# A change to a kernel

A Trainium2 kernel in raw Bass. Each change is traced through the code before it is run; then its result is given, and at the end why.

## The inputs

From the reference program:

~~~python
kernel_name = 'mk_gnn_resnorm_d1_gnn_r8_b1df4f'
_drawn_inputs = setup_inputs
def setup_inputs(seed: int=0):
    np.random.seed(seed)
    _w = jnp.asarray
    def _rec_inputs():
        import jax
        import jax.numpy as jnp
        _gk = jax.random.key(seed)
        x = -0.0005121 + 1.001 * jax.random.normal(jax.random.fold_in(_gk, 1), (6250, 64), jnp.float32)
        src = jax.random.randint(jax.random.fold_in(_gk, 2), (200000,), 0, 6250, jnp.int32)
        dst = jnp.minimum((6250 * jax.random.uniform(jax.random.fold_in(_gk, 3), (200000,)) ** 2.0).astype(jnp.int32), 49999)
        _o = jnp.argsort(dst, stable=True)
        src = src[_o]
        dst = dst[_o]
        edge_attr_64 = -6.74381e-05 + 0.999835 * jax.random.normal(jax.random.fold_in(_gk, 11), (200000, 64), jnp.float32)
        return (x, src, dst, edge_attr_64)
    x, src, dst, edge_attr_64 = _rec_inputs()
    def _L0_gnn_setup():
        import jax, jax.numpy as jnp
        import numpy as np
        N_NODES = 6250
        N_EDGES = 156250
        D_NODE = 64
        D_EDGE = 64
        M_OUT = 64
        U_OUT = 64
        key = jax.random.key(seed)
        k1, k2, k3, k4, k5, k6 = jax.random.split(key, 6)
        H = jax.random.normal(k1, (N_NODES, D_NODE), dtype=jnp.float32)
        Xe = jax.random.normal(k2, (N_EDGES, D_EDGE), dtype=jnp.float32)
        id_Xe = jax.random.randint(k3, (2, N_EDGES), 0, N_NODES, dtype=jnp.int64)
        M_W = jax.random.normal(k4, (M_OUT, D_NODE + D_EDGE), dtype=jnp.float32) * 0.05
        M_b = jnp.zeros((M_OUT,), dtype=jnp.float32)
        U_W = jax.random.normal(k5, (U_OUT, D_NODE + M_OUT), dtype=jnp.float32) * 0.05
        U_b = jnp.zeros((U_OUT,), dtype=jnp.float32)
        return {'H': H, 'Xe': Xe, 'id_Xe': id_Xe, 'M_W': M_W, 'M_b': M_b, 'U_W': U_W, 'U_b': U_b}
    _L0_gnn_all = _L0_gnn_setup()
    _L0_gnn_in = {k: v for k, v in _L0_gnn_all.items() if k in ('M_W', 'M_b', 'U_W', 'U_b')}
    del _L0_gnn_all
    return {'x': x, 'src': src, 'dst': dst, 'edge_attr_64': edge_attr_64, 'L0_gnn_M_W': _L0_gnn_in['M_W'], 'L0_gnn_M_b': _L0_gnn_in['M_b'], 'L0_gnn_U_W': _L0_gnn_in['U_W'], 'L0_gnn_U_b': _L0_gnn_in['U_b']}
def setup_inputs(seed=0):
    import zlib
    import numpy as np
    out = dict(_drawn_inputs(seed))
    spreads = {'L0_gnn_M_b': (0.0, 0.1), 'L0_gnn_U_b': (0.0, 0.1)}
    factors = {}
    for name, (base, spread) in spreads.items():
        noise = np.random.default_rng([zlib.crc32(name.encode()), seed]).standard_normal(out[name].shape)
        drawn = base * np.exp(spread * noise) if base else spread * noise
        out[name] = jnp.asarray(drawn.astype(out[name].dtype))
    for name, factor in factors.items():
        out[name] = (out[name] * factor).astype(out[name].dtype)
    return out
~~~

## The kernel

This version passes the check below. Parts that the changes do not touch are left out, as marked.

~~~python
import numpy as np
import concourse.bass as bass
from concourse import mybir
from contextlib import ExitStack
def gnn_residual_layernorm_kernel(
    nc: bass.Bass,
    x: bass.AP,
    src: bass.AP,
    dst: bass.AP,
    edge_attr: bass.AP,
    M_W: bass.AP,
    M_b: bass.AP,
    U_W: bass.AP,
    U_b: bass.AP,
    out: bass.AP,
):
    fp32 = mybir.dt.float32
    bf16 = mybir.dt.bfloat16
    i32 = mybir.dt.int32
    ALU = mybir.AluOpType
    ACT = mybir.ActivationFunctionType
    AX = mybir.AxisListType
    P = 128
    N, D = x.shape
    NE = src.shape[0]
    TILES = 8
    PAIRS = TILES // 2
    CHUNK = TILES * P
    NC = NE // CHUNK
    TAIL = NE - NC * CHUNK
    TW = TAIL // P
    TP = TAIL - TW * P
    TT = TW + 1
    TQ = -(-TT // 2)
    SLOTS = 3
    PT = TILES - 1
    PE_EDGES = PT * P
    ROUNDS = NC // SLOTS
    W = 128
    NW = -(-N // W)
    NFULL = N // W
    NLAST = N - NFULL * W
    MISS = 8192.0
    assert N <= MISS and P == 128
    PARTS = [(0, 17), (17, 33), (33, NW)]
    FB = 8
    XB = 4
    X_FIRST = NFULL // 2 // FB * FB
    EPS = 1e-5
    FIRST_PICKED = 2
    def gathered_by(r):
        if isinstance(r, int) and r < FIRST_PICKED:
            return (r + 1) * 16 * TILES
        return r * (16 * PT) + 16 * (FIRST_PICKED * TILES - (FIRST_PICKED - 1) * PT)
    def loaded_by(r):
        if isinstance(r, int) and r < FIRST_PICKED:
            return (r + 1) * 16
        return r * 32 - (FIRST_PICKED - 2) * 16
    NB = NC - P
    assert NC % SLOTS == 0 and 0 < TP and TT <= TILES and 0 < NB < P
    def whole_chunks(edge_values):
        return edge_values[0:NC * CHUNK].rearrange("(c p j) -> c p j", p=P, j=TILES)
    def chunk_parts(edge_values):
        rows = edge_values[0:NC * CHUNK].rearrange("(c e) -> c e", e=CHUNK)
        return (rows[:, 0:PE_EDGES].rearrange("c (p j) -> c p j", p=P),
                rows[:, PE_EDGES:CHUNK].rearrange("c (p j) -> c p j", p=P))
# ... lines 67 to 75 left out
    def tail_parts(edge_rows):
        return (edge_rows[T0:T1].rearrange("(p j) -> p j", p=P),
                edge_rows[T1:NE].rearrange("(p j) -> p j", p=TP))
    edge_tail = (edge_attr[T0:T1, :].rearrange("(p j) d -> p (j d)", p=P), edge_attr[T1:NE, :])
    dst_rows = dst[0:NC * CHUNK].rearrange("(c n) -> c n", n=CHUNK)
    dst_tail_row = dst[NC * CHUNK:NE].rearrange("(c n) -> c n", c=1)
    x_blocks = x[0:NFULL * W, :].rearrange("(b p) d -> p b d", p=W)
    out_blocks = out[0:NFULL * W, :].rearrange("(b p) d -> p b d", p=W)
    ctx = ExitStack()
    with ctx:
        def sb(name, shape, dt=fp32):
            return ctx.enter_context(nc.sbuf_tensor(name, shape, dt))
        def pb(name):
            return ctx.enter_context(nc.psum_tensor(name, [P, 512], fp32))
        Y_rows = nc.dram_tensor("Y_rows", [N, D], fp32, kind="Internal").ap()
        Y_blocks = Y_rows[0:NFULL * W, :].rearrange("(b p) d -> p b d", p=W)
        def sem(name):
            return ctx.enter_context(nc.semaphore(name))
        def sems(name):
            return [sem(f"{name}{u}") for u in range(SLOTS)]
# ... lines 96 to 108 left out
        dst_last = sb("dst_last", [P, TT], i32)
        edges = [sb(f"edges{u}", [P, TILES * D]) for u in range(SLOTS)]
        edges_T = [sb(f"edges_T{u}", [P, PAIRS * P]) for u in range(SLOTS)]
        messages = [sb(f"messages{u}", [P, TILES * D]) for u in range(SLOTS)]
        onehot = [sb(f"onehot{u}", [P, TILES, W]) for u in range(SLOTS)]
        XZ = sb("XZ", [P, NW * W + W])
        xb = sb("xb", [P, NW, D])
        Y_hm = sb("Y_hm", [P, NW, 2 * D], bf16)
        Y_l = sb("Y_l", [P, NW, D], bf16)
        block_start = sb("block_start", [P, NW, P], bf16)
        node_i = sb("node_i", [P, 1], i32)
        node = sb("node", [P, 1])
        ident = sb("ident", [P, P])
        count = sb("count", [P, W], i32)
        window_start = sb("window_start", [P, NW])
        window_start_i = sb("window_start_i", [P, NW], i32)
# ... lines 125 to 127 left out
        w_gathered = sb("w_gathered", [P, 2 * D])
        ident_stack = sb("ident_stack", [P, D])
        w_edges = sb("w_edges", [P, 2 * D])
        w_update = sb("w_update", [P, D])
        m_bias = sb("m_bias", [P, 1, D])
        u_bias = sb("u_bias", [D, 1])
        dst_check = sb("dst_check", [P, 2, CHUNK], i32)
        dst_check_last = sb("dst_check_last", [1, TAIL], i32)
        least = sb("least", [P, 3])
        most = sb("most", [P, 3])
        span = sb("span", [P, 3])
        base_row = sb("base_row", [1, 2 * P])
        base_i = sb("base_i", [1, 2 * P], i32)
        base = sb("base", [P, 2 * P])
        widest = sb("widest", [1, 1])
        spread = sb("spread", [1, 1], i32)
        Y = sb("Y", [P, NW, D])
        h = Y
        sq = sb("sq", [P, NW, D])
        update_T = [sb(f"update_T{k}", [D, XB * W]) for k in range(SLOTS)]
        total = sb("total", [P, NW])
        mean = sb("mean", [P, NW])
        var = sb("var", [P, NW])
        std = sb("std", [P, NW])
        eps_col = sb("eps_col", [P, 1])
        p_edges_T = pb("p_edges_T")
        p_base = pb("p_base")
        p_Y = [p_edges_T, p_base]
        p_messages = [pb(f"p_messages{u}") for u in range(SLOTS)]
# ... lines 157 to 166 left out
        s_ident = sem("s_ident")
        s_iota = sem("s_iota")
        s_cleared = sem("s_cleared")
        s_w_loaded = sem("s_w_loaded")
        s_bias_loaded = sem("s_bias_loaded")
        s_x_loaded = sem("s_x_loaded")
        s_x_rest_loaded = sem("s_x_rest_loaded")
        s_check_loaded = sem("s_check_loaded")
        s_last_cleared = sem("s_last_cleared")
        s_src_last_loaded = sem("s_src_last_loaded")
        s_dst_last_loaded = sem("s_dst_last_loaded")
        s_w_T = sem("s_w_T")
        s_w_ready = sem("s_w_ready")
        s_x_T = sem("s_x_T")
        s_x_copied = sem("s_x_copied")
        s_least = sem("s_least")
        s_least_T = sem("s_least_T")
        s_base_row = sem("s_base_row")
        s_base_spread = sem("s_base_spread")
        s_base = sem("s_base")
        s_base_copied = sem("s_base_copied")
        s_dve = sem("s_dve")
# ... lines 189 to 209 left out
        s_block_start = sem("s_block_start")
        s_Y_rest = sem("s_Y_rest")
        s_Y_summed = sem("s_Y_summed")
        s_Y = sem("s_Y")
# ... lines 214 to 227 left out
        groups = [(b, min(b + FB, NW)) for b in range(0, NW, FB)]
        stores = sum((min(b1, NFULL) > b0) + (b1 > NFULL) for b0, b1 in groups)
        x_groups = [(b, min(b + XB, NW)) for b in range(0, NW, XB)]
        block = ctx.enter_context(nc.Block())
        @block.sync
        def _(sp):
            def load_src(chunk, u, picked=False):
                if picked:
                    sp.dma_start(srcs[u][:, 0:PT], src_parts[0][chunk]).then_inc(s_src_loaded[u], 16)
                else:
                    sp.dma_start(srcs[u][:, :], src_whole[chunk]).then_inc(s_src_loaded[u], 16)
            def load_dst(chunk, u, picked=False):
                if picked:
                    sp.dma_start(dsts[u][:, 0:PT], dst_parts[0][chunk]).then_inc(s_dst_loaded[u], 16)
                    sp.dma_start(dsts[u][:, PT:TILES], dst_parts[1][chunk]).then_inc(s_dst_loaded[u], 16)
                else:
                    sp.dma_start(dsts[u][:, :], dst_whole[chunk]).then_inc(s_dst_loaded[u], 16)
            def load_edges(chunk, u, picked=False):
                if picked:
                    sp.dma_start(edges[u][:, 0:PT * D], edge_parts[0][chunk]).then_inc(s_edges_loaded[u], 16)
                    sp.dma_start(edges[u][:, PT * D:TILES * D],
                                 edge_parts[1][chunk]).then_inc(s_edges_loaded[u], 16)
                else:
                    sp.dma_start(edges[u][:, :], edge_whole[chunk]).then_inc(s_edges_loaded[u], 16)
            def load_round_src(r):
                sp.dma_start(src_all[:, :, :], src_rounds[r].unsqueeze(0)
                             .to_broadcast([P, SLOTS, P])).then_inc(s_round_src, 16)
            for u in range(SLOTS):
                load_src(u, u)
            sp.dma_start(m_stage[:, :, :, :], M_W.rearrange("o (h d) -> o h d", h=2).unsqueeze(2)
                         .to_broadcast([D, 2, 2, D])).then_inc(s_w_loaded, 16)
            sp.dma_start(u_stage[:, :], U_W).then_inc(s_w_loaded, 16)
            sp.dma_start(m_bias[:, 0, :], M_b.rearrange("(a d) -> a d", a=1)
                         .to_broadcast([P, D])).then_inc(s_bias_loaded, 16)
            sp.dma_start(u_bias[:, :], U_b.rearrange("(d a) -> d a", a=1)).then_inc(s_bias_loaded, 16)
            for u in range(SLOTS):
                load_edges(u, u)
                load_dst(u, u)
            load_round_src(FIRST_PICKED)
            sp.wait_ge(s_last_cleared, 1)
            for tail, last, loaded in ((tail_parts(src), src_last, s_src_last_loaded),
                                       (tail_parts(dst), dst_last, s_dst_last_loaded)):
                sp.dma_start(last[:, 0:TW], tail[0]).then_inc(loaded, 16)
                sp.dma_start(last[0:TP, TW:TT], tail[1]).then_inc(loaded, 16)
            for g, (b0, b1) in enumerate(groups):
                sp.wait_ge(s_Y, g + 1)
                full = min(b1, NFULL)
                if full > b0:
                    sp.dma_start(Y_blocks[:, b0:full, :], Y[:, b0:full, :]).then_inc(s_Y_stored, 16)
                if b1 > NFULL:
                    sp.dma_start(Y_rows[NFULL * W:N, :], Y[0:NLAST, NFULL, :]).then_inc(s_Y_stored, 16)
            def load_chunk(r, u):
                chunk = r * SLOTS + u
                picked = not (isinstance(r, int) and r < FIRST_PICKED)
                sp.wait_ge(s_gathered[u], gathered_by(r - 1))
                load_src(chunk, u, picked)
                sp.wait_ge(s_edges_T, chunk - (SLOTS - 1))
                load_edges(chunk, u, picked)
                sp.wait_ge(s_chunk_added, chunk - (SLOTS - 1))
                load_dst(chunk, u, picked)
# ... lines 288 to 309 left out
        def _(pool):
            nc.gpsimd.memset(ident[:, :], 0.0).then_inc(s_ident, 1)
            pool.wait_ge(s_ident, 1)
            nc.gpsimd.affine_select(out=ident[:, :], in_=ident[:, :], compare_op=ALU.not_equal, fill=1.0,
                                    base=0, pattern=[[-1, P]], channel_multiplier=1).then_inc(s_ident, 1)
            nc.gpsimd.iota(count[:, :], pattern=[[1, W]], base=0, channel_multiplier=0)
            nc.gpsimd.iota(window_start_i[:, :], pattern=[[W, NW]], base=0,
                           channel_multiplier=0)
            nc.gpsimd.iota(node_i[:, :], pattern=[[1, 1]], base=0, channel_multiplier=1).then_inc(s_iota, 1)
            def gather(u, index, tiles=TILES, last_parts=P, rows=gathered, table=Y_rows):
                for j in range(tiles):
                    parts = last_parts if j == tiles - 1 else P
                    nc.gpsimd.indirect_dma_start(
                        out=rows[u][0:parts, j * D:(j + 1) * D], out_offset=None, in_=table,
                        in_offset=bass.IndirectOffsetOnAxis(ap=index[0:parts, j:j + 1], axis=0),
                    ).then_inc(s_gathered[u], 16)
            for u in range(SLOTS):
                pool.wait_ge(s_src_loaded[u], 16)
                gather(u, srcs[u], rows=x_rows, table=x[:, :])
            pool.wait_ge(s_Y_stored, 16 * stores)
            for u in range(SLOTS):
                pool.wait_ge(s_src_loaded[u], 2 * 16)
                gather(u, srcs[u])
            with pool.Fori(FIRST_PICKED, ROUNDS) as r:
                for u in range(SLOTS):
                    pool.wait_ge(s_src_loaded[u], (r + 1) * 16)
                    pool.wait_ge(s_rows_added, r * SLOTS + (u - SLOTS + 1))
                    pool.sem_inc(s_slot_taken, 1)
                    gather(u, srcs[u], PT)
            pool.wait_ge(s_src_last_loaded, 2 * 16)
            pool.wait_ge(s_rows_added, NC - SLOTS + 1)
            gather(0, src_last, TT, TP)
            def apply_to_rows(g, values, op, done):
                b0, b1 = groups[g]
                nc.gpsimd.tensor_tensor(h[:, b0:b1, :], h[:, b0:b1, :],
                                        values[:, b0:b1].unsqueeze(2).to_broadcast([P, b1 - b0, D]),
                                        op).then_inc(done, 1)
            for g in range(len(groups) + 2):
                if g < len(groups):
                    pool.wait_ge(s_mean, g + 1)
                    apply_to_rows(g, mean, ALU.add, s_centered)
                if g >= 2:
                    pool.wait_ge(s_scale, g - 1)
                    apply_to_rows(g - 2, std, ALU.mult, s_normed)
        @block.scalar
        def _(act):
            act.dma_start(xb[:, 0:X_FIRST, :], x_blocks[:, 0:X_FIRST, :]).then_inc(s_x_loaded, 16)
            act.dma_start(dst_check[:, 0, :], dst_rows[0:P, :]).then_inc(s_check_loaded, 16)
            act.dma_start(dst_check[0:NB, 1, :], dst_rows[P:NC, :]).then_inc(s_check_loaded, 16)
            act.dma_start(dst_check_last[:, :], dst_tail_row).then_inc(s_check_loaded, 16)
            act.dma_start(xb[:, X_FIRST:NFULL, :], x_blocks[:, X_FIRST:NFULL, :]).then_inc(s_x_rest_loaded, 16)
            act.wait_ge(s_cleared, 1)
            act.dma_start(xb[0:NLAST, NFULL, :], x[NFULL * W:N, :]).then_inc(s_x_rest_loaded, 16)
            def copy_part(target, source):
                nc.scalar.copy(target, source).then_inc(s_Y_split, 1)
            def copy_first(g):
                b0, b1 = groups[g]
                act.wait_ge(s_Y, g + 1)
                copy_part(Y_hm[:, b0:b1, 0:D], Y[:, b0:b1, :])
            act.wait_ge(s_iota, 1)
            for g, (b0, b1) in enumerate(groups):
                for k in range(g * FB // XB, min((g + 1) * FB // XB, len(x_groups))):
                    c0, c1 = x_groups[k]
                    act.wait_ge(s_x_T, k + 1)
                    nc.scalar.copy(XZ[0:D, c0 * W:c1 * W],
                                   p_messages[k % SLOTS][0:D, 0:(c1 - c0) * W]).then_inc(s_x_copied, 1)
                nc.scalar.copy(block_start[:, b0:b1, :], window_start_i[:, b0:b1].unsqueeze(2)
                               .to_broadcast([P, b1 - b0, P])).then_inc(s_block_start, 1)
                if g >= 2:
                    copy_first(g - 2)
            for g in range(len(groups) - 2, len(groups)):
                copy_first(g)
            def copy_edges_T(chunk, u, pairs=PAIRS):
                act.wait_ge(s_edges_T, chunk + 1)
                nc.scalar.copy(edges_T[u][:, 0:pairs * P], p_edges_T[:, 0:pairs * P]).then_inc(s_edges_T_copied, 1)
            def rectify(chunk, u, pairs=PAIRS):
                act.wait_ge(s_rows_added, chunk + 1)
                nc.scalar.activation(messages[u][:, 0:pairs * P], p_messages[u][:, 0:pairs * P],
                                     ACT.Relu).then_inc(s_messages, 1)
            copy_edges_T(0, 0)
            def chunk_steps(r, u):
                chunk = r * SLOTS + u
                copy_edges_T(chunk + 1, (u + 1) % SLOTS)
                rectify(chunk, u)
# ... lines 394 to 398 left out
            for u in range(SLOTS):
                copy_edges_T(u + 1, (u + 1) % SLOTS)
                act.wait_ge(s_x_rows_T, u + 1)
                nc.scalar.copy(x_rows_T[:, :], p_x_rows_T[:, 0:PAIRS * P]).then_inc(s_x_rows_T_copied, 1)
                for rest, part, source in parts[u:u + 1] + (parts[SLOTS:] if u == SLOTS - 1 else []):
                    act.wait_ge(s_Y_rest, rest)
                    copy_part(part, source)
                rectify(u, u)
            with act.Fori(1, ROUNDS - 1) as r:
                for u in range(SLOTS):
                    chunk_steps(r, u)
                act.wait_ge(s_picked, r)
                nc.scalar.copy(picked_hm[:, :], p_picked_hm[:, 0:SLOTS * P])
                nc.scalar.copy(picked_l[:, :], p_picked_l[:, 0:SLOTS * P]).then_inc(s_picked_copied, 1)
            for u in range(SLOTS):
                chunk_steps(ROUNDS - 1, u)
            rectify(NC, 0, TQ)
            act.wait_ge(s_bias_loaded, 2 * 16)
            def relu_update(k):
                b0, b1 = x_groups[k]
                if k >= SLOTS:
                    act.wait_ge(s_update, k - SLOTS + 1)
                act.wait_ge(s_update_T, k + 1)
                nc.scalar.activation(update_T[k % SLOTS][:, 0:(b1 - b0) * W],
                                     p_update_T[k % SLOTS][0:D, 0:(b1 - b0) * W],
                                     ACT.Relu, bias=u_bias[:, 0:1]).then_inc(s_update_relu, 1)
            def square(g):
                b0, b1 = groups[g]
                act.wait_ge(s_centered, g + 1)
                nc.scalar.activation(sq[:, b0:b1, :], h[:, b0:b1, :], ACT.Square).then_inc(s_squared, 1)
            def root(g):
                b0, b1 = groups[g]
                act.wait_ge(s_var, g + 1)
                nc.scalar.activation(std[:, b0:b1], var[:, b0:b1], ACT.Sqrt, bias=eps_col[:, 0:1],
                                     scale=1.0 / D).then_inc(s_std, 1)
# ... lines 434 to 441 left out
        def _(dve):
            chain = [0]
            def link(ins):
                chain[0] += 1
                ins.then_inc(s_dve, 1)
                dve.wait_ge(s_dve, chain[0])
            nc.vector.memset(xb[:, NFULL, :], 0.0).then_inc(s_cleared, 1)
            nc.vector.memset(dst_last[:, :], -1).then_inc(s_last_cleared, 1)
            nc.vector.memset(ones[:, :], 1.0)
            nc.vector.memset(eps_col[:, :], EPS)
            nc.vector.memset(w_gathered[:, :], 0.0)
            link(nc.vector.memset(w_edges[:, :], 0.0))
            dve.wait_ge(s_iota, 1)
            nc.vector.tensor_copy(p_count, count[:, :])
            nc.vector.tensor_copy(node[:, :], node_i[:, :])
            nc.vector.tensor_copy(window_start[:, :], window_start_i[:, :])
            dve.wait_ge(s_w_T, 1)
            nc.vector.tensor_copy(w_gathered[0:D, 0:D], p_setup[0:D, 0:D])
            nc.vector.tensor_copy(w_gathered[D:P, D:2 * D], p_setup[D:P, 0:D])
# ... lines 461 to 463 left out
            for half in range(2):
                nc.vector.tensor_copy(ident_stack[half * D:(half + 1) * D, :],
                                      ident[half * D:(half + 1) * D, half * D:(half + 1) * D])
            def check_dst(k, n, rows):
                nc.vector.tensor_reduce(least[0:n, k:k + 1], rows, AX.X, ALU.min)
                link(nc.vector.tensor_reduce(most[0:n, k:k + 1], rows, AX.X, ALU.max))
                return nc.vector.tensor_tensor(span[0:n, k:k + 1], most[0:n, k:k + 1], least[0:n, k:k + 1],
                                               ALU.subtract)
            def first_rest(g):
                b0, b1 = groups[g]
                dve.wait_ge(s_Y_split, g + 1)
                nc.vector.tensor_tensor(sq[:, b0:b1, :], Y[:, b0:b1, :], Y_hm[:, b0:b1, 0:D],
                                        ALU.subtract).then_inc(s_Y_rest, 1)
            def second_rest(half, part):
                dve.wait_ge(s_Y_split, part)
                nc.vector.tensor_tensor(sq[:, half, :], sq[:, half, :], Y_hm[:, half, D:2 * D],
                                        ALU.subtract).then_inc(s_Y_rest, 1)
            dve.wait_ge(s_bias_loaded, 2 * 16)
            for g, (b0, b1) in enumerate(groups):
                dve.wait_ge(s_Y_summed, g + 1)
                nc.vector.tensor_tensor(Y[:, b0:b1, :],
                                        p_Y[g % 2][:, 0:(b1 - b0) * D].rearrange("p (b d) -> p b d", d=D),
                                        m_bias[:, :, :].to_broadcast([P, b1 - b0, D]), ALU.add).then_inc(s_Y, 1)
                if g == 0:
                    dve.wait_ge(s_check_loaded, 3 * 16)
                    check_dst(0, P, dst_check[:, 0, :])
                elif g == 1:
                    check_dst(1, NB, dst_check[0:NB, 1, :])
                elif g == 2:
                    check_dst(2, 1, dst_check_last[:, :]).then_inc(s_least, 1)
                    nc.vector.memset(XZ[D:P, :], 0.0)
                else:
                    first_rest(g - 3)
            dve.wait_ge(s_least_T, 1)
            nc.vector.tensor_copy(base_row[:, 0:NC], p_setup[0:1, 0:NC])
            nc.vector.tensor_copy(base_row[:, NC:NC + 1], least[0:1, 2:3]).then_inc(s_base_row, 1)
            nc.vector.tensor_copy(base_i[:, 0:NC], p_setup[0:1, 0:NC])
            nc.vector.tensor_copy(base_i[:, NC:NC + 1], least[0:1, 2:3])
            link(nc.vector.reduce_max(widest[:, :], p_setup[0:1, 2 * P:2 * P + NC], AX.X))
            link(nc.vector.tensor_tensor(widest[:, :], widest[:, :], span[0:1, 2:3], ALU.max))
            nc.vector.tensor_scalar(spread[:, :], widest[:, :], float(W), None, ALU.is_ge).then_inc(s_base, 1)
            dve.wait_ge(s_base_spread, 1)
            nc.vector.tensor_copy(base[:, 0:NC + 1], p_base[:, 0:NC + 1]).then_inc(s_base_copied, 1)
            dve.wait_ge(s_base_copied, 1)
            dve.wait_ge(s_base, 1)
            for g in range(len(groups) - 3, len(groups)):
                first_rest(g)
            dve.wait_ge(s_block_start, len(groups))
            count_b = p_count.unsqueeze(1).to_broadcast([P, TILES, W])
            def compare(u, start, nodes, tiles):
                nc.vector.scalar_tensor_tensor(
                    out=onehot[u][:, 0:tiles, :], in0=count_b[:, 0:tiles, :], scalar=start,
                    in1=nodes[:, :].unsqueeze(2).to_broadcast([P, tiles, W]),
                    op0=ALU.add, op1=ALU.is_equal).then_inc(s_onehot, 1)
# ... lines 518 to 533 left out
            def compare_src(k):
                b0, b1 = PARTS[k]
                for u in range(SLOTS):
                    match = src_match.bitcast(bf16)[:, u * P:(u + 1) * P]
                    last = nc.vector.tensor_tensor(onehot_src[k][:, :, u, :],
                                                   match.unsqueeze(1).to_broadcast([P, b1 - b0, P]),
                                                   block_start[:, b0:b1, :], ALU.is_equal)
                last.then_inc(s_onehot_src, 1)
            def pick(r, u):
                if u == 0:
                    match_src(r)
                compare_src(u)
            def add_m_bias(chunk, u):
                dve.wait_ge(s_summed, chunk + 1)
                sums = p_messages[u][:, :].rearrange("p (t d) -> p t d", d=D)
                nc.vector.tensor_tensor(sums, sums, m_bias[:, :, :].to_broadcast([P, TILES, D]),
                                        ALU.add).then_inc(s_rows_added, 1)
            def add_rows(chunk, u, gathered_count, tiles):
                dve.wait_ge(s_summed, chunk + 1)
                dve.wait_ge(s_gathered[u], gathered_count)
                sums = p_messages[u][:, 0:tiles * D]
                nc.vector.tensor_tensor(sums, sums, gathered[u][:, 0:tiles * D],
                                        ALU.add).then_inc(s_rows_added, 1)
            def one_window(chunk, u, nodes, loaded, loaded_count, tiles=TILES, following=None):
                start = dve.value_load(base_i[0:1, bass.ds(chunk, 1)], min_val=0, max_val=N - 1)
                dve.wait_ge(s_window, chunk + 1)
                columns = XZ[D:P, bass.ds(start, W)]
                nc.vector.tensor_tensor(columns, columns, p_windows[u],
                                        ALU.add).then_inc(s_chunk_added, 1)
                if following is not None:
                    first_compare(chunk + 1, *following)
            def first_compare(chunk, u, nodes, loaded, loaded_count, tiles=TILES):
                dve.wait_ge(loaded, loaded_count)
                compare(u, base[:, bass.ds(chunk, 1)], nodes, tiles)
            def all_windows(chunk, u, nodes, loaded, loaded_count, tiles=TILES, following=None):
                with dve.Fori(0, NW) as w:
                    dve.wait_ge(loaded, loaded_count)
                    compare(u, window_start[:, bass.ds(w, 1)], nodes, tiles)
                    dve.wait_ge(s_window, chunk * NW + w + 1)
                    columns = XZ[D:P, bass.ds(w * W, W)]
                    nc.vector.tensor_tensor(columns, columns, p_windows[u],
                                            ALU.add).then_inc(s_window_added, 1)
                dve.wait_ge(s_window_added, (chunk + 1) * NW)
                dve.sem_inc(s_chunk_added, 1)
            def chunks(windows):
                last_chunk = (0, dst_last, s_dst_last_loaded, 2 * 16, TT)
                def nodes_of(r, u):
                    return (u, dsts[u], s_dst_loaded[u], loaded_by(r))
                def following(r, u):
                    return nodes_of(r + (u == SLOTS - 1), (u + 1) % SLOTS)
                def round_steps(r, tiles, more=True):
                    for u in range(SLOTS):
                        add_rows(r * SLOTS + u, u, gathered_by(r), tiles)
                        if u < SLOTS - 1:
                            pick(r, u + 1)
                        elif more:
                            pick(r + 1, 0)
                        windows(r * SLOTS + u, *nodes_of(r, u), following=following(r, u))
                if windows is one_window:
                    first_compare(0, *nodes_of(0, 0))
                for u in range(SLOTS):
                    add_m_bias(u, u)
                    if u == SLOTS - 1:
                        pick(1, 0)
                    windows(u, *nodes_of(0, u), following=following(0, u))
                    if u < 2:
                        second_rest((slice(0, X_FIRST), slice(X_FIRST, NW))[u], len(groups) + 1 + u)
                round_steps(1, TILES)
                with dve.Fori(FIRST_PICKED, ROUNDS - 2) as r:
                    round_steps(r, PT)
                round_steps(ROUNDS - 2, PT, more=False)
                for u in range(SLOTS):
                    add_rows(NC - SLOTS + u, u, gathered_by(ROUNDS - 1), PT)
                    windows(NC - SLOTS + u, *nodes_of(ROUNDS - 1, u),
                            following=last_chunk if u == SLOTS - 1 else following(ROUNDS - 1, u))
                add_rows(NC, 0, gathered_by(ROUNDS - 1) + TT * 16, TT)
                windows(NC, *last_chunk)
# ... lines 611 to 615 left out
            def add_x(g):
                b0, b1 = groups[g]
                hg = h[:, b0:b1, :]
                dve.wait_ge(s_update, min((g + 1) * FB // XB, len(x_groups)))
                nc.vector.tensor_tensor(hg, p_update[g % 2][:, 0:(b1 - b0) * D].rearrange("p (b d) -> p b d", d=D),
                                        xb[:, b0:b1, :], ALU.add).then_inc(s_h, 1)
                dve.wait_ge(s_h, g + 1)
                link(nc.vector.reduce_sum(total[:, b0:b1], hg, AX.X))
                nc.vector.tensor_scalar(mean[:, b0:b1], total[:, b0:b1], -1.0 / D, None,
                                        ALU.mult).then_inc(s_mean, 1)
            def sum_squares(g):
                b0, b1 = groups[g]
                dve.wait_ge(s_squared, g + 1)
                nc.vector.reduce_sum(var[:, b0:b1], sq[:, b0:b1, :], AX.X).then_inc(s_var, 1)
            def invert(g):
                b0, b1 = groups[g]
                dve.wait_ge(s_std, g + 1)
                nc.vector.reciprocal(std[:, b0:b1], std[:, b0:b1]).then_inc(s_scale, 1)
# ... lines 634 to 641 left out
        def _(pe):
            def spread_base():
                pe.wait_ge(s_least, 1)
                for k, n in ((0, P), (1, NB)):
                    nc.tensor.transpose(p_setup[0:1, k * P:k * P + n], least[0:n, k:k + 1], ident[0:n, 0:n])
                    last = nc.tensor.transpose(p_setup[0:1, (2 + k) * P:(2 + k) * P + n], span[0:n, k:k + 1],
                                               ident[0:n, 0:n])
                last.then_inc(s_least_T, 1)
                pe.wait_ge(s_base_row, 1)
                nc.tensor.matmul(p_base[:, 0:NC + 1], ones[0:1, :], base_row[0:1, 0:NC + 1],
                                 start=True, stop=True).then_inc(s_base_spread, 1)
            pe.wait_ge(s_ident, 2)
            pe.wait_ge(s_w_loaded, 2 * 16)
            for k, w in enumerate((m_stage[:, 0, :, :].rearrange("o t d -> o (t d)"),
                                   m_stage[:, 1, :, :].rearrange("o t d -> o (t d)"), u_stage[:, :])):
                last = nc.tensor.transpose(p_setup[:, k * D:(k + 1) * D], w, ident[0:D, 0:D])
            last.then_inc(s_w_T, 1)
            def transpose_x(g):
                if x_groups[g][0] == X_FIRST:
                    pe.wait_ge(s_x_rest_loaded, 2 * 16)
                if g >= SLOTS:
                    pe.wait_ge(s_x_copied, g - SLOTS + 1)
                b0, b1 = x_groups[g]
                for b in range(b0, b1):
                    last = nc.tensor.transpose(p_messages[g % SLOTS][0:D, (b - b0) * W:(b - b0 + 1) * W],
                                               xb[:, b, :], ident[:, :])
                last.then_inc(s_x_T, 1)
            def sum_Y(g):
                b0, b1 = groups[g]
                pe.wait_ge(s_x_copied, min((g + 1) * FB // XB, len(x_groups)))
                if g >= 2:
                    pe.wait_ge(s_Y, g - 1)
                for b in range(b0, b1):
                    last = nc.tensor.matmul(p_Y[g % 2][:, (b - b0) * D:(b - b0 + 1) * D],
                                            XZ[0:D, b * W:(b + 1) * W], w_gathered[0:D, 0:D], start=True, stop=True)
                last.then_inc(s_Y_summed, 1)
            pe.wait_ge(s_x_loaded, 16)
            pe.wait_ge(s_w_ready, 1)
            for g in range(len(groups)):
                for k in range(g * FB // XB, min((g + 1) * FB // XB, len(x_groups))):
                    transpose_x(k)
                if g >= 1:
                    sum_Y(g - 1)
            sum_Y(len(groups) - 1)
            pe.wait_ge(s_Y, len(groups))
            spread_base()
            def transpose_edges(u, edges_count, pairs=PAIRS):
                pe.wait_ge(s_edges_loaded[u], edges_count)
                for q in range(pairs):
                    last = nc.tensor.transpose(p_edges_T[:, q * P:(q + 1) * P], edges[u][:, q * P:(q + 1) * P],
                                               ident[:, :])
                last.then_inc(s_edges_T, 1)
            def add_edges(chunk, u, pairs=PAIRS, done=False):
                pe.wait_ge(s_edges_T_copied, chunk + 1)
                for q in range(pairs):
                    last = nc.tensor.matmul(p_messages[u][:, q * P:(q + 1) * P], edges_T[u][:, q * P:(q + 1) * P],
                                            w_edges[:, :], start=(q == 0), stop=(done and q == pairs - 1))
                if done:
                    last.then_inc(s_summed, 1)
            def add_picked(u):
                nc.tensor.matmul(p_messages[u][:, PT * D:TILES * D], picked_hm[:, u * P:(u + 1) * P],
                                 ident_stack[:, :], start=False, stop=False)
                nc.tensor.matmul(p_messages[u][:, PT * D:TILES * D], picked_l[:, u * P:(u + 1) * P],
                                 ident_stack[:, :], start=False, stop=True).then_inc(s_summed, 1)
            def add_x_rows(u):
                pe.wait_ge(s_gathered[u], gathered_by(0))
                for q in range(PAIRS):
                    last = nc.tensor.transpose(p_x_rows_T[:, q * P:(q + 1) * P], x_rows[u][:, q * P:(q + 1) * P],
                                               ident[:, :])
                last.then_inc(s_x_rows_T, 1)
                pe.wait_ge(s_x_rows_T_copied, u + 1)
                for q in range(PAIRS):
                    last = nc.tensor.matmul(p_messages[u][:, q * P:(q + 1) * P], x_rows_T[:, q * P:(q + 1) * P],
                                            w_gathered[:, :], start=False, stop=(q == PAIRS - 1))
                last.then_inc(s_summed, 1)
# ... lines 717 to 719 left out
                def edges_of(b):
                    return onehot_src[k][:, b - b0, :, :].rearrange("p u e -> p (u e)")
# ... lines 722 to 732 left out
            def sum_window(u, tiles):
                for j in range(tiles):
                    last = nc.tensor.matmul(p_windows[u], messages[u][:, j * D:(j + 1) * D],
                                            onehot[u][:, j, :], start=(j == 0), stop=(j == tiles - 1))
                last.then_inc(s_window, 1)
            def one_window(chunk, u, tiles=TILES):
                pe.wait_ge(s_messages, chunk + 1)
                pe.wait_ge(s_onehot, chunk + 1)
                sum_window(u, tiles)
            def all_windows(chunk, u, tiles=TILES):
                with pe.Fori(0, NW) as w:
                    pe.wait_ge(s_messages, chunk + 1)
                    pe.wait_ge(s_onehot, chunk * NW + w + 1)
                    sum_window(u, tiles)
            def chunks(windows):
                transpose_edges(0, loaded_by(0))
                add_edges(0, 0)
                pe.wait_ge(s_base_copied, 1)
                for u in range(SLOTS):
                    v = (u + 1) % SLOTS
                    transpose_edges(v, loaded_by(int(v == 0)))
                    add_x_rows(u)
                    windows(u, u)
                    add_edges(u + 1, v, done=(v == 0))
                pe.wait_ge(s_Y_split, len(groups) + 4)
                for u in range(SLOTS):
                    chunk, v = SLOTS + u, (u + 1) % SLOTS
                    transpose_edges(v, loaded_by(1 + (v == 0)))
                    pick(chunk, u)
                    windows(chunk, u)
                    add_edges(chunk + 1, v, done=(v > 0))
                with pe.Fori(FIRST_PICKED, ROUNDS - 1) as r:
                    for u in range(SLOTS):
                        chunk, v = r * SLOTS + u, (u + 1) % SLOTS
                        transpose_edges(v, loaded_by(r + (v == 0)))
                        if u == 0:
                            pe.wait_ge(s_picked_copied, r - 1)
                        add_picked(u)
                        pick(chunk, u)
                        windows(chunk, u)
                        add_edges(chunk + 1, v)
                for u in range(SLOTS):
                    chunk, v = (ROUNDS - 1) * SLOTS + u, (u + 1) % SLOTS
                    last = u == SLOTS - 1
                    transpose_edges(v, loaded_by(ROUNDS - 1) + (32 if last else 0), TQ if last else PAIRS)
                    if u == 0:
                        pe.wait_ge(s_picked_copied, ROUNDS - 2)
                    add_picked(u)
                    windows(chunk, u)
                    add_edges(chunk + 1, v, TQ if last else PAIRS, done=last)
                windows(NC, 0, TT)
            pe.wait_ge(s_base, 1)
            is_spread = pe.value_load(spread[0:1, 0:1], min_val=0, max_val=1)
            with pe.If(is_spread == 0):
                chunks(one_window)
            with pe.Else():
                chunks(all_windows)
            pe.wait_ge(s_chunk_added, NC + 1)
            def sum_update(k):
                b0, b1 = x_groups[k]
                if k >= SLOTS:
                    pe.wait_ge(s_update_relu, k - SLOTS + 1)
                nc.tensor.matmul(p_update_T[k % SLOTS][0:D, 0:(b1 - b0) * W], w_update[:, :],
                                 XZ[:, b0 * W:b1 * W], start=True, stop=True).then_inc(s_update_T, 1)
            def turn_update(k):
                g = k * XB // FB
                first = groups[g][0]
                if g >= 2:
                    pe.wait_ge(s_h, g - 1)
                pe.wait_ge(s_update_relu, k + 1)
                b0, b1 = x_groups[k]
                for b in range(b0, b1):
                    last = nc.tensor.transpose(p_update[g % 2][:, (b - first) * D:(b - first + 1) * D],
                                               update_T[k % SLOTS][:, (b - b0) * W:(b - b0 + 1) * W],
                                               ident[0:D, 0:D])
                last.then_inc(s_update, 1)
            for k in range(len(x_groups) + 1):
                if k < len(x_groups):
# ... lines 811 to 813 left out
_INS = ['x', 'src', 'dst', 'edge_attr_64', 'L0_gnn_M_W', 'L0_gnn_M_b', 'L0_gnn_U_W', 'L0_gnn_U_b']
_OUTS = [((6250, 64), 'float32')]
def kernel(**inputs):
# ... lines 817 to 822 left out
    for name in _INS:
        a = _np.ascontiguousarray(inputs[name])
        arrays[f"in_{name}_dram"] = a
        args.append(nc.dram_tensor(f"in_{name}_dram", a.shape, _mybir.dt.from_np(a.dtype), kind="ExternalInput").ap())
    for i, (shape, dtype) in enumerate(_OUTS):
        dt = _mybir.dt.from_np(_np.dtype(dtype))
        args.append(nc.dram_tensor(f"out_{i}_dram", shape, dt, kind="ExternalOutput").ap())
# ... lines 830 to 833 left out
~~~

## The check

Each version is built for the chip and then run in the instruction-level simulator with its race detector on. The run must end, and the outputs must be finite and agree with the reference within bounds. A version can fail by a data race, a semaphore race, a deadlock, NaN or inf, wrong values, a read of memory that it has not written, or a refusal by the build. The simulator fills memory that was never written with NaN and refuses most reads of bytes that still belong to an earlier tile.

## Change 1, to the kernel above

~~~diff
--- before.py
+++ after.py
@@ -112,6 +112,7 @@
         messages = [sb(f"messages{u}", [P, TILES * D]) for u in range(SLOTS)]
         onehot = [sb(f"onehot{u}", [P, TILES, W]) for u in range(SLOTS)]
         XZ = sb("XZ", [P, NW * W + W])
+        x_pairs_T = sb("x_pairs_T", [P, -(-NW // 2) * W])
         xb = sb("xb", [P, NW, D])
         Y_hm = sb("Y_hm", [P, NW, 2 * D], bf16)
         Y_l = sb("Y_l", [P, NW, D], bf16)
@@ -131,7 +132,7 @@
         w_update = sb("w_update", [P, D])
         m_bias = sb("m_bias", [P, 1, D])
         u_bias = sb("u_bias", [D, 1])
-        dst_check = sb("dst_check", [P, 2, CHUNK], i32)
+        dst_check = [onehot[k][:, :, :].rearrange("p t w -> p (t w)").bitcast(i32) for k in (1, 2)]
         dst_check_last = sb("dst_check_last", [1, TAIL], i32)
         least = sb("least", [P, 3])
         most = sb("most", [P, 3])
@@ -144,7 +145,7 @@
         Y = sb("Y", [P, NW, D])
         h = Y
         sq = sb("sq", [P, NW, D])
-        update_T = [sb(f"update_T{k}", [D, XB * W]) for k in range(SLOTS)]
+        update_T = [onehot[k][0:D, 0:XB, :].rearrange("p t w -> p (t w)") for k in range(SLOTS)]
         total = sb("total", [P, NW])
         mean = sb("mean", [P, NW])
         var = sb("var", [P, NW])
@@ -179,6 +180,7 @@
         s_w_ready = sem("s_w_ready")
         s_x_T = sem("s_x_T")
         s_x_copied = sem("s_x_copied")
+        s_XZ = sem("s_XZ")
         s_least = sem("s_least")
         s_least_T = sem("s_least_T")
         s_base_row = sem("s_base_row")
@@ -252,14 +254,15 @@
             def load_round_src(r):
                 sp.dma_start(src_all[:, :, :], src_rounds[r].unsqueeze(0)
                              .to_broadcast([P, SLOTS, P])).then_inc(s_round_src, 16)
-            for u in range(SLOTS):
-                load_src(u, u)
+            load_src(0, 0)
             sp.dma_start(m_stage[:, :, :, :], M_W.rearrange("o (h d) -> o h d", h=2).unsqueeze(2)
                          .to_broadcast([D, 2, 2, D])).then_inc(s_w_loaded, 16)
             sp.dma_start(u_stage[:, :], U_W).then_inc(s_w_loaded, 16)
             sp.dma_start(m_bias[:, 0, :], M_b.rearrange("(a d) -> a d", a=1)
                          .to_broadcast([P, D])).then_inc(s_bias_loaded, 16)
             sp.dma_start(u_bias[:, :], U_b.rearrange("(d a) -> d a", a=1)).then_inc(s_bias_loaded, 16)
+            for u in range(1, SLOTS):
+                load_src(u, u)
             for u in range(SLOTS):
                 load_edges(u, u)
                 load_dst(u, u)
@@ -353,32 +356,35 @@
                     apply_to_rows(g - 2, std, ALU.mult, s_normed)
         @block.scalar
         def _(act):
-            act.dma_start(xb[:, 0:X_FIRST, :], x_blocks[:, 0:X_FIRST, :]).then_inc(s_x_loaded, 16)
-            act.dma_start(dst_check[:, 0, :], dst_rows[0:P, :]).then_inc(s_check_loaded, 16)
-            act.dma_start(dst_check[0:NB, 1, :], dst_rows[P:NC, :]).then_inc(s_check_loaded, 16)
+            act.dma_start(xb[:, 0:FB, :], x_blocks[:, 0:FB, :]).then_inc(s_x_loaded, 16)
+            act.dma_start(xb[:, FB:X_FIRST, :], x_blocks[:, FB:X_FIRST, :]).then_inc(s_x_loaded, 16)
+            act.dma_start(dst_check[0], dst_rows[0:P, :]).then_inc(s_check_loaded, 16)
+            act.dma_start(xb[:, X_FIRST:NFULL, :], x_blocks[:, X_FIRST:NFULL, :]).then_inc(s_x_rest_loaded, 16)
+            act.dma_start(dst_check[1][0:NB, :], dst_rows[P:NC, :]).then_inc(s_check_loaded, 16)
             act.dma_start(dst_check_last[:, :], dst_tail_row).then_inc(s_check_loaded, 16)
-            act.dma_start(xb[:, X_FIRST:NFULL, :], x_blocks[:, X_FIRST:NFULL, :]).then_inc(s_x_rest_loaded, 16)
             act.wait_ge(s_cleared, 1)
             act.dma_start(xb[0:NLAST, NFULL, :], x[NFULL * W:N, :]).then_inc(s_x_rest_loaded, 16)
+            def copy_block_start(b0, b1):
+                nc.scalar.copy(block_start[:, b0:b1, :], window_start_i[:, b0:b1].unsqueeze(2)
+                               .to_broadcast([P, b1 - b0, P])).then_inc(s_block_start, 1)
+            act.wait_ge(s_iota, 1)
+            copy_block_start(0, FB)
             def copy_part(target, source):
                 nc.scalar.copy(target, source).then_inc(s_Y_split, 1)
             def copy_first(g):
                 b0, b1 = groups[g]
                 act.wait_ge(s_Y, g + 1)
                 copy_part(Y_hm[:, b0:b1, 0:D], Y[:, b0:b1, :])
-            act.wait_ge(s_iota, 1)
             for g, (b0, b1) in enumerate(groups):
-                for k in range(g * FB // XB, min((g + 1) * FB // XB, len(x_groups))):
-                    c0, c1 = x_groups[k]
-                    act.wait_ge(s_x_T, k + 1)
-                    nc.scalar.copy(XZ[0:D, c0 * W:c1 * W],
-                                   p_messages[k % SLOTS][0:D, 0:(c1 - c0) * W]).then_inc(s_x_copied, 1)
-                nc.scalar.copy(block_start[:, b0:b1, :], window_start_i[:, b0:b1].unsqueeze(2)
-                               .to_broadcast([P, b1 - b0, P])).then_inc(s_block_start, 1)
+                act.wait_ge(s_x_T, g + 1)
+                pairs, rows = -(-(b1 - b0) // 2), min(b1 - b0, 2) * D
+                nc.scalar.copy(x_pairs_T[0:rows, b0 // 2 * W:(b0 // 2 + pairs) * W],
+                               p_messages[g % SLOTS][0:rows, 0:pairs * W]).then_inc(s_x_copied, 1)
                 if g >= 2:
                     copy_first(g - 2)
             for g in range(len(groups) - 2, len(groups)):
                 copy_first(g)
+            copy_block_start(FB, NW)
             def copy_edges_T(chunk, u, pairs=PAIRS):
                 act.wait_ge(s_edges_T, chunk + 1)
                 nc.scalar.copy(edges_T[u][:, 0:pairs * P], p_edges_T[:, 0:pairs * P]).then_inc(s_edges_T_copied, 1)
@@ -404,6 +410,12 @@
                     act.wait_ge(s_Y_rest, rest)
                     copy_part(part, source)
                 rectify(u, u)
+            x_rows_of = XZ[0:D, 0:NFULL * W].rearrange("d (q two w) -> d q two w", two=2, w=W)
+            pairs_T = x_pairs_T[:, 0:NFULL // 2 * W].rearrange("p (q w) -> p q w", w=W)
+            for half in range(2):
+                nc.scalar.copy(x_rows_of[:, :, half, :], pairs_T[half * D:(half + 1) * D, :, :])
+            nc.scalar.copy(XZ[0:D, NFULL * W:NW * W],
+                           x_pairs_T[0:D, NFULL // 2 * W:(NFULL // 2 + 1) * W]).then_inc(s_XZ, 1)
             with act.Fori(1, ROUNDS - 1) as r:
                 for u in range(SLOTS):
                     chunk_steps(r, u)
@@ -451,6 +463,7 @@
             nc.vector.memset(eps_col[:, :], EPS)
             nc.vector.memset(w_gathered[:, :], 0.0)
             link(nc.vector.memset(w_edges[:, :], 0.0))
+            nc.vector.memset(XZ[D:P, 0:X_FIRST * W], 0.0)
             dve.wait_ge(s_iota, 1)
             nc.vector.tensor_copy(p_count, count[:, :])
             nc.vector.tensor_copy(node[:, :], node_i[:, :])
@@ -486,13 +499,14 @@
                                         m_bias[:, :, :].to_broadcast([P, b1 - b0, D]), ALU.add).then_inc(s_Y, 1)
                 if g == 0:
                     dve.wait_ge(s_check_loaded, 3 * 16)
-                    check_dst(0, P, dst_check[:, 0, :])
+                    check_dst(0, P, dst_check[0])
                 elif g == 1:
-                    check_dst(1, NB, dst_check[0:NB, 1, :])
+                    check_dst(1, NB, dst_check[1][0:NB, :])
                 elif g == 2:
                     check_dst(2, 1, dst_check_last[:, :]).then_inc(s_least, 1)
-                    nc.vector.memset(XZ[D:P, :], 0.0)
                 else:
+                    if g == 3:
+                        nc.vector.memset(XZ[D:P, X_FIRST * W:], 0.0)
                     first_rest(g - 3)
             dve.wait_ge(s_least_T, 1)
             nc.vector.tensor_copy(base_row[:, 0:NC], p_setup[0:1, 0:NC])
@@ -508,7 +522,7 @@
             dve.wait_ge(s_base, 1)
             for g in range(len(groups) - 3, len(groups)):
                 first_rest(g)
-            dve.wait_ge(s_block_start, len(groups))
+            dve.wait_ge(s_block_start, 2)
             count_b = p_count.unsqueeze(1).to_broadcast([P, TILES, W])
             def compare(u, start, nodes, tiles):
                 nc.vector.scalar_tensor_tensor(
@@ -650,38 +664,41 @@
                 pe.wait_ge(s_base_row, 1)
                 nc.tensor.matmul(p_base[:, 0:NC + 1], ones[0:1, :], base_row[0:1, 0:NC + 1],
                                  start=True, stop=True).then_inc(s_base_spread, 1)
+            def transpose_x(g):
+                if g < 2:
+                    pe.wait_ge(s_x_loaded, (g + 1) * 16)
+                if groups[g][0] == X_FIRST:
+                    pe.wait_ge(s_x_rest_loaded, 2 * 16)
+                if g >= SLOTS:
+                    pe.wait_ge(s_x_copied, g - SLOTS + 1)
+                b0, b1 = groups[g]
+                for b in range(b0, b1, 2):
+                    n = min(2, b1 - b)
+                    last = nc.tensor.transpose(p_messages[g % SLOTS][0:n * D, (b - b0) // 2 * W:((b - b0) // 2 + 1) * W],
+                                               xb[:, b:b + n, :].rearrange("p n d -> p (n d)"), ident[:, :])
+                last.then_inc(s_x_T, 1)
+            def sum_Y(g):
+                b0, b1 = groups[g]
+                pe.wait_ge(s_x_copied, g + 1)
+                if g >= 2:
+                    pe.wait_ge(s_Y, g - 1)
+                for b in range(b0, b1, 2):
+                    width = min(2, b1 - b) * D
+                    last = nc.tensor.matmul(p_Y[g % 2][:, (b - b0) * D:(b - b0) * D + width],
+                                            x_pairs_T[0:width, b // 2 * W:(b // 2 + 1) * W],
+                                            w_gathered[0:width, 0:width], start=True, stop=True)
+                last.then_inc(s_Y_summed, 1)
             pe.wait_ge(s_ident, 2)
             pe.wait_ge(s_w_loaded, 2 * 16)
             for k, w in enumerate((m_stage[:, 0, :, :].rearrange("o t d -> o (t d)"),
                                    m_stage[:, 1, :, :].rearrange("o t d -> o (t d)"), u_stage[:, :])):
                 last = nc.tensor.transpose(p_setup[:, k * D:(k + 1) * D], w, ident[0:D, 0:D])
             last.then_inc(s_w_T, 1)
-            def transpose_x(g):
-                if x_groups[g][0] == X_FIRST:
-                    pe.wait_ge(s_x_rest_loaded, 2 * 16)
-                if g >= SLOTS:
-                    pe.wait_ge(s_x_copied, g - SLOTS + 1)
-                b0, b1 = x_groups[g]
-                for b in range(b0, b1):
-                    last = nc.tensor.transpose(p_messages[g % SLOTS][0:D, (b - b0) * W:(b - b0 + 1) * W],
-                                               xb[:, b, :], ident[:, :])
-                last.then_inc(s_x_T, 1)
-            def sum_Y(g):
-                b0, b1 = groups[g]
-                pe.wait_ge(s_x_copied, min((g + 1) * FB // XB, len(x_groups)))
-                if g >= 2:
-                    pe.wait_ge(s_Y, g - 1)
-                for b in range(b0, b1):
-                    last = nc.tensor.matmul(p_Y[g % 2][:, (b - b0) * D:(b - b0 + 1) * D],
-                                            XZ[0:D, b * W:(b + 1) * W], w_gathered[0:D, 0:D], start=True, stop=True)
-                last.then_inc(s_Y_summed, 1)
-            pe.wait_ge(s_x_loaded, 16)
+            transpose_x(0)
             pe.wait_ge(s_w_ready, 1)
-            for g in range(len(groups)):
-                for k in range(g * FB // XB, min((g + 1) * FB // XB, len(x_groups))):
-                    transpose_x(k)
-                if g >= 1:
-                    sum_Y(g - 1)
+            for g in range(1, len(groups)):
+                transpose_x(g)
+                sum_Y(g - 1)
             sum_Y(len(groups) - 1)
             pe.wait_ge(s_Y, len(groups))
             spread_base()
@@ -788,6 +805,7 @@
             with pe.Else():
                 chunks(all_windows)
             pe.wait_ge(s_chunk_added, NC + 1)
+            pe.wait_ge(s_XZ, 1)
             def sum_update(k):
                 b0, b1 = x_groups[k]
                 if k >= SLOTS:
~~~

### Trace

1. Hunks in order, with N=6250, NW=49, NFULL=48, NC=195, FB=8, X_FIRST=24, 7 groups and SLOTS=3.
 - a: new SBUF `x_pairs_T` [128, 25*128].
 - b: `dst_check` becomes int32 views of `onehot[1]` and `onehot[2]`.
 - c: `update_T` becomes views of `onehot[0..2]`, rows 0:64.
 - d: new semaphore `s_XZ`.
 - e: SP loads of src 1 and 2 move after the bias loads.
 - f: ACT splits the first x load into blocks 0:8 and 8:24, both on `s_x_loaded`, and reorders the check loads. `block_start` is filled by two copies and x copies go by pairs per group.
 - g: ACT fills `XZ[0:D]` after the first three chunks and increments `s_XZ`.
 - h: DVE memset of `XZ[D:P]` is split at column 24*128.
 - i: `check_dst` operands change, and DVE waits for `s_block_start` 2.
 - j: PE transposes pairs and multiplies by the whole `w_gathered`; the `s_x_loaded` wait moves into `transpose_x`.
 - k: PE waits for `s_XZ`.

2. Space: `x_pairs_T` adds 3200*4 = 12800 B per partition. The old `dst_check` gave 8192 B and the old `update_T` 3*512*4 = 6144 B, so 14336 B go. The total shrinks by 1536 B.

3. `dst_check` on `onehot`: can a DMA overwrite a live one-hot? The loads are issued at ACT's start. DVE executes `dve.wait_ge(s_check_loaded, 3 * 16)` before `check_dst(0, P, dst_check[0])`. Three DMAs give 48, so the wait demands all of them. The first printed write by `compare` to slot 1 or 2 is much later on DVE, behind the `s_least_T` and `s_base_copied` waits; `s_least` rises only after the third check, behind the `link` waits. `dst_check[1][0:67]`, on `onehot[2]`, is loaded and rows 0:67 are read. Each view is 8*128 = 1024 int32, equal to CHUNK. No hazard appears in the printed lines; other aliases of `onehot` would be in lines left out.

4. `update_T` on `onehot`: can `relu_update(0)` write while PE still reads `onehot[0]`? PE waits `pe.wait_ge(s_chunk_added, NC + 1)` after its last window, then issues `sum_update`, whose matmul increments `s_update_T`. ACT waits for that before writing. The Trainium skill states that matmuls complete in program order, so earlier one-hot reads are finished. Width 4*128 = 512 matches XB*W. This closes.

5. SP reorder: `s_src_loaded[u]` still gets one 16 per load, and the Pool waits for 16 before gathering. The next load of that slot waits for `gathered_by(0)` = 128, after which the earlier load is consumed. It closes.

6. The split x load. ACT issues:
 `act.dma_start(xb[:, 0:FB, :], ...).then_inc(s_x_loaded, 16)`
 `act.dma_start(xb[:, FB:X_FIRST, :], ...).then_inc(s_x_loaded, 16)`
 with no wait between them. Both are in flight on one semaphore. PE executes, for g=0, `pe.wait_ge(s_x_loaded, (g + 1) * 16)`, that is 16, then transposes blocks 0:8. For g=1 it waits for 32.
 Does 16 mean the first DMA has landed? The semaphore can reach 32 without PE having acted in between, and no line orders the second DMA's increments after the wait. The Trainium skill's DMA page says each participating engine posts its own +1, that completion is not FIFO per issuing engine, and that with two DMAs sharing a semaphore a wait for the first 16 may be met by increments of the second. Thus 16 can be, say, 12 from the first and 4 from the second, with some partitions of `xb[:, 0:8, :]` still unwritten. The wait for 32 is sound; the wait for 16 is not.

7. Is the partial wait perhaps protected as other shared counters are? `s_w_loaded` is waited at 2*16 of two DMAs, `s_bias_loaded` at 2*16, `s_x_rest_loaded` at 2*16, and `s_check_loaded` at 3*16. These are full totals. For `s_src_loaded[u]` a second load follows the consumer's gather. Before the change, `s_x_loaded` had one DMA and one wait for 16. So nothing comparable protects the new wait; the suspicion stands. The DMAs are issued in program order on ACT, but issue order is not completion order.

8. Pair transposes: group 0 has pairs (0,1) to (6,7). Each transpose takes [128,128] and writes `p_messages[g % 3][0:128, i*128:(i+1)*128]`, i=0..3, 512 fp32, one bank. Group 6 has one block, giving 64 rows. ACT copies rows = min(1,2)*64 = 64 there and 128 elsewhere, pairs 4 or 1. Column start b0//2*128 runs 0, 512, ..., 3072, and the last ends at 3200. Reuse of bank 0 by g=3 waits `s_x_copied` 1, raised by copy 0. The one increment per group agrees with `sum_Y`'s `g + 1`.

9. `sum_Y`: lhsT is 128 rows, `[x_b; x_{b+1}]`, and rhs is `w_gathered`, with weight blocks at [0:64,0:64] and [64:128,64:128] and zeros elsewhere by its memset. Output 128 columns carry blocks b and b+1 in order. The last block uses width 64. `p_Y` columns go to 512, and reuse waits `s_Y` g-1. Values agree. `transpose_x(0)` now precedes `s_w_ready`, but it needs only `xb` and `ident`; `s_ident` 2 was awaited.

10. Deadlock: PE at g=3 needs `s_x_rest_loaded` 32, of which the final DMA waits only for `s_cleared`, DVE's first memset. `s_Y` needs `s_bias_loaded` and `s_check_loaded`, neither blocked by PE. ACT's `copy_first(g-2)` needs `s_Y`, from a `sum_Y` that PE issues after `transpose_x(g-1)`, already copied. No cycle.

11. `XZ`: the early memset covers columns 0:3072 of rows 64:128, the later one the rest through 6400. DVE adds come later on DVE. ACT fills rows 0:64: two halves of [64,24,128] and the last 128 columns, in all 49*128. The ACT source was written by ACT earlier; PE consumed it through `s_x_copied`, and ACT has since waited for later PE work, so the read follows. `s_XZ` is raised by the last copy on a strict FIFO engine and PE waits for it before `sum_update`.

12. `block_start`: two copies cover 0:8 and 8:49, two increments, and DVE waits for 2. Nothing printed reads it before that wait.

13. Ranking: the only fault is step 6, reached at PE's first `transpose_x`, independently of data. It is a wait for 16 that either of two unordered DMAs' increments can meet; a data race on `xb` is its consequence. Since the wait itself is ambiguous on every schedule, the forecast is a semaphore race on `s_x_loaded`.

Verdict before the run: it fails with a semaphore race (chance of passing: 7 in 100).

### Result

The version failed with a semaphore race.

~~~text
SemaphoreRace: PE (I-1951) waits for semaphore $105 s_x_loaded >= 16, which can be met by Activation (I-545) (incremented it to 16) and also by Activation (I-546) (incremented it to 32): on hardware the wait may pass after either.
~~~

## Trying a fix

Step 6 found this fault. Activation's I-545 and I-546 are the two unordered x loads, both raising s_x_loaded ($105); PE's I-1951 is the wait for 16 in transpose_x(0). Each load needs its own semaphore. Waiting for 32 in group 0 would undo the split's purpose.

~~~diff
--- before.py
+++ after.py
@@ -172,4 +172,5 @@
         s_bias_loaded = sem("s_bias_loaded")
         s_x_loaded = sem("s_x_loaded")
+        s_x_next_loaded = sem("s_x_next_loaded")
         s_x_rest_loaded = sem("s_x_rest_loaded")
         s_check_loaded = sem("s_check_loaded")
@@ -358,5 +359,5 @@
         def _(act):
             act.dma_start(xb[:, 0:FB, :], x_blocks[:, 0:FB, :]).then_inc(s_x_loaded, 16)
-            act.dma_start(xb[:, FB:X_FIRST, :], x_blocks[:, FB:X_FIRST, :]).then_inc(s_x_loaded, 16)
+            act.dma_start(xb[:, FB:X_FIRST, :], x_blocks[:, FB:X_FIRST, :]).then_inc(s_x_next_loaded, 16)
             act.dma_start(dst_check[0], dst_rows[0:P, :]).then_inc(s_check_loaded, 16)
             act.dma_start(xb[:, X_FIRST:NFULL, :], x_blocks[:, X_FIRST:NFULL, :]).then_inc(s_x_rest_loaded, 16)
@@ -667,5 +668,5 @@
             def transpose_x(g):
                 if g < 2:
-                    pe.wait_ge(s_x_loaded, (g + 1) * 16)
+                    pe.wait_ge((s_x_loaded, s_x_next_loaded)[g], 16)
                 if groups[g][0] == X_FIRST:
                     pe.wait_ge(s_x_rest_loaded, 2 * 16)
~~~

Each of the two semaphores now has one DMA and one wait for its full 16, so neither wait can be met by the other load. Group 2's blocks 16:24 are covered by group 1's wait. One more semaphore is taken and no SBUF space. The remaining risk is a second fault that the early stop hid, in the aliases of onehot or the late fill of XZ; the printed waits order both, so passing is likely. Chance of passing: 88 in 100.

The patched version passed the check.

The run confirms that one semaphore per load clears the message and that no second fault lay behind it in the simulator; the patched version was not run on a chip. The patch cures the fault, adds no further order, and keeps the split load and the rest of the change. The try's "Each load needs its own semaphore" is stricter than the rule: on one semaphore the wait for 16 would also be safe if the second load's increments were ordered after that wait or after the first load's. The forecast's "the printed waits order both" covers only the printed aliases of `onehot`.

## Why change 1 failed

The rule comes from the Trainium skill's DMA page: increments of several DMAs in flight on one semaphore mix, so a count below their total does not show which of them landed. Before the change a single DMA raised `s_x_loaded`, and 16 was its total.

A chip could be harmed: by that page, increments of the second DMA can fill the count while blocks 0 to 7 are partly unwritten, so PE would transpose stale rows.

The trace in hindsight. The forecast was right. Step 6 decided it, and step 7 compared four other shared load semaphores with their totals, 2*16 or 3*16; recounting agrees. Step 3 left other aliases of `onehot` open because lines are left out; step 5 leans on `load_chunk`, whose calls are not printed. The patched version keeps the `onehot` views, the pair transposes, the split memsets and `s_XZ`, so its pass settles those doubts in the simulator only.

To carry over. When several DMAs raise the same semaphore, compare each wait with the total of all the DMAs that may be in flight: a wait for a part of it needs a semaphore of its own for the DMAs it counts, or every increment it does not count ordered after the wait or after the increments it counts.
